# Edge histogram by source tile: compare tile numbers instead of raw source indices, and rebalance the split between the Vector and Scalar engines

A Trainium2 kernel in raw Bass, reviewed for correctness before it was run.

## The reference

~~~python
import numpy as np
import jax
import jax.numpy as jnp
def _softmax(x, axis=-1):
    return jax.nn.softmax(x, axis=axis)
def _gelu(x):
    return jax.nn.gelu(x, approximate=True)
def _silu(x):
    return jax.nn.silu(x)
def _sigmoid(x):
    return jax.nn.sigmoid(x)
def _layernorm(x, axis=-1, eps=1e-05):
    m = jnp.mean(x, axis=axis, keepdims=True)
    v = jnp.var(x, axis=axis, keepdims=True)
    return (x - m) / jnp.sqrt(v + eps)
def _scatter_add(tgt, idx, src, axis=0):
    return tgt.at[idx].add(src)
def _segment_sum(src, seg, n):
    return jax.ops.segment_sum(src, seg, n)
kernel_name = 'mk_gnn_ffn_d1_gnn_r8_0d09bc'
def setup_inputs(seed: int=0):
    np.random.seed(seed)
    _w = jnp.asarray
    def _rec_inputs():
        import jax
        import jax.numpy as jnp
        _gk = jax.random.key(seed)
        x = -0.000125 + 0.9999 * jax.random.normal(jax.random.fold_in(_gk, 1), (8192, 512), jnp.float32)
        src = jax.random.randint(jax.random.fold_in(_gk, 2), (131072,), 0, 8192, jnp.int32)
        dst = jax.random.randint(jax.random.fold_in(_gk, 3), (131072,), 0, 8192, jnp.int32)
        _o = jnp.argsort(dst, stable=True)
        src = src[_o]
        dst = dst[_o]
        edge_weight = jax.random.uniform(jax.random.fold_in(_gk, 12), (131072,), jnp.float32, 0.0, 0.999998)
        return (x, src, dst, edge_weight)
    x, src, dst, edge_weight = _rec_inputs()
    def _L0_gnn_setup():
        import jax, jax.numpy as jnp
        import numpy as np
        N_NODES = 8192
        N_EDGES = 65536
        FEAT_DIM = 512
        EMBED_DIM = 512
        key = jax.random.key(seed)
        k1, k2, k3, k4, k5 = jax.random.split(key, 5)
        x = jax.random.normal(k1, (N_NODES, FEAT_DIM), dtype=jnp.float32)
        limit = float(np.sqrt(6.0 / (EMBED_DIM + FEAT_DIM)))
        weight = jax.random.uniform(k2, (EMBED_DIM, FEAT_DIM), dtype=jnp.float32, minval=-limit, maxval=limit)
        row = jax.random.randint(k3, (N_EDGES,), 0, N_NODES, dtype=jnp.int64)
        col = jax.random.randint(k4, (N_EDGES,), 0, N_NODES, dtype=jnp.int64)
        vals = jax.random.uniform(k5, (N_EDGES,), dtype=jnp.float32)
        return {'x': x, 'weight': weight, 'row': row, 'col': col, 'vals': vals}
    _L0_gnn_all = _L0_gnn_setup()
    _L0_gnn_in = {k: v for k, v in _L0_gnn_all.items() if k in ('weight',)}
    del _L0_gnn_all
    def _L0_ffn_setup():
        import jax, jax.numpy as jnp
        import numpy as np
        MARK_AX = 0
        OP_MUL = 1
        OPCODE_BASE = 2
        ALU_LO, ALU_HI = (64, 80)
        AX_CARRY_LO, AX_CARRY_HI = (96, 112)
        OUTPUT_LO, OUTPUT_HI = (128, 144)
        NIB_A, NIB_B, RESULT, OP_START = (0, 1, 2, 3)
        GE_DIM = 160
        N_POS = 8
        N_LAYERS = 7
        OPCODE = 27
        def _decode_nibble(x16):
            return jnp.argmax(x16 > 0.5, axis=-1).astype(x16.dtype)
        key = jax.random.key(seed)
        k1, k2, k3 = jax.random.split(key, 3)
        x_bd = jax.random.uniform(k1, (4, 1024, 512), dtype=jnp.float32)
        W = jax.random.normal(k2, (N_LAYERS, GE_DIM, GE_DIM), dtype=jnp.float32) * 0.05
        b = jax.random.normal(k3, (N_LAYERS, GE_DIM), dtype=jnp.float32) * 0.01
        return {'x_bd': x_bd, 'W': W, 'b': b}
    _L0_ffn_all = _L0_ffn_setup()
    _L0_ffn_in = {k: v for k, v in _L0_ffn_all.items() if k in ('W', 'b')}
    del _L0_ffn_all
    return {'x': x, 'src': src, 'dst': dst, 'edge_weight': edge_weight, 'L0_gnn_weight': _L0_gnn_in['weight'], 'L0_ffn_W': _L0_ffn_in['W'], 'L0_ffn_b': _L0_ffn_in['b']}
def reference(x, src, dst, edge_weight, L0_gnn_weight, L0_ffn_W, L0_ffn_b):
    import jax
    import jax.numpy as jnp
    def _L0_gnn_ref(x, weight, row, col, vals):
        import jax, jax.numpy as jnp
        import numpy as np
        N_NODES = 8192
        N_EDGES = 65536
        FEAT_DIM = 512
        EMBED_DIM = 512
        h = jnp.einsum('nf,ef->ne', x, weight)
        msgs = vals[:, None] * h[col]
        out = jax.ops.segment_sum(msgs, row, num_segments=N_NODES)
        return out
    def _L0_ffn_ref(x_bd, W, b):
        import jax, jax.numpy as jnp
        import numpy as np
        MARK_AX = 0
        OP_MUL = 1
        OPCODE_BASE = 2
        ALU_LO, ALU_HI = (64, 80)
        AX_CARRY_LO, AX_CARRY_HI = (96, 112)
        OUTPUT_LO, OUTPUT_HI = (128, 144)
        NIB_A, NIB_B, RESULT, OP_START = (0, 1, 2, 3)
        GE_DIM = 160
        N_POS = 8
        N_LAYERS = 7
        OPCODE = 27
        def _decode_nibble(x16):
            return jnp.argmax(x16 > 0.5, axis=-1).astype(x16.dtype)
        B, S, D = x_bd.shape
        mask = (x_bd[..., MARK_AX] >= 0.5) & (x_bd[..., OP_MUL] >= 0.5)
        a_lo = _decode_nibble(x_bd[..., ALU_LO:ALU_LO + 16])
        a_hi = _decode_nibble(x_bd[..., ALU_HI:ALU_HI + 16])
        b_lo = _decode_nibble(x_bd[..., AX_CARRY_LO:AX_CARRY_LO + 16])
        b_hi = _decode_nibble(x_bd[..., AX_CARRY_HI:AX_CARRY_HI + 16])
        op_val = x_bd[..., OPCODE_BASE + OPCODE]
        x_ge = jnp.zeros((B, S, N_POS, GE_DIM), dtype=x_bd.dtype)
        x_ge = x_ge.at[..., 0, NIB_A].set(a_lo)
        x_ge = x_ge.at[..., 1, NIB_A].set(a_hi)
        x_ge = x_ge.at[..., 0, NIB_B].set(b_lo)
        x_ge = x_ge.at[..., 1, NIB_B].set(b_hi)
        x_ge = x_ge.at[..., :, OP_START + OPCODE].set(op_val[..., None])
        h = x_ge
        for i in range(N_LAYERS):
            h = jnp.einsum('bspd,ed->bspe', h, W[i]) + b[i]
            if i < N_LAYERS - 1:
                h = jax.nn.relu(h)
        res_lo = jnp.clip(jnp.round(h[..., 0, RESULT]), 0, 15).astype(jnp.int32)
        res_hi = jnp.clip(jnp.round(h[..., 1, RESULT]), 0, 15).astype(jnp.int32)
        m = mask[..., None].astype(x_bd.dtype)
        add_lo = 2.0 * jax.nn.one_hot(res_lo, 16, dtype=x_bd.dtype) * m
        add_hi = 2.0 * jax.nn.one_hot(res_hi, 16, dtype=x_bd.dtype) * m
        out = x_bd.at[..., OUTPUT_LO:OUTPUT_LO + 16].add(add_lo)
        out = out.at[..., OUTPUT_HI:OUTPUT_HI + 16].add(add_hi)
        return out
    x = x + _L0_gnn_ref(_layernorm(x, axis=-1), L0_gnn_weight, src, dst, edge_weight)
    x = x + _L0_ffn_ref(_layernorm(x, axis=-1)[None], L0_ffn_W, L0_ffn_b)[0]
    return x
_drawn_inputs = setup_inputs
def setup_inputs(seed=0):
    import zlib
    import numpy as np
    out = dict(_drawn_inputs(seed))
    spreads = {}
    factors = {}
    for name, (base, spread) in spreads.items():
        noise = np.random.default_rng([zlib.crc32(name.encode()), seed]).standard_normal(out[name].shape)
        drawn = base * np.exp(spread * noise) if base else spread * noise
        out[name] = jnp.asarray(drawn.astype(out[name].dtype))
    for name, factor in factors.items():
        out[name] = (out[name] * factor).astype(out[name].dtype)
    return out
~~~

## The kernel before

This version passed the check below.

Parts that the change does not touch are left out, as marked.

~~~python
from contextlib import ExitStack
import concourse.bass as bass
from concourse import mybir
F32 = mybir.dt.float32
F32R = mybir.dt.float32r
I32 = mybir.dt.int32
BF16 = mybir.dt.bfloat16
ALU = mybir.AluOpType
ACT = mybir.ActivationFunctionType
AX_X = mybir.AxisListType.X
def gnn_ffn(nc, x, src, dst, edge_weight, gnn_w, ffn_w, ffn_b, out):
    P = 128
    N, D = x.shape
    E = src.shape[0]
    T = N // P
    COLS = E // P
    CHUNKS = COLS + T
    SPLIT = 32
    BLK = 16
    ROWS = CHUNKS * P
    KD = D // P
    REC = 3
    Q = 8
    S_ITERS = COLS // (4 * Q)
    RING = 8
    ROUNDS = CHUNKS // RING
    FULL = COLS // RING
    PART = 4
    LAG = PART - 1
    AGG = 4
    LOADS = 8
    L, G = ffn_w.shape[0], ffn_w.shape[1]
    GH = G // 2
    GP = 96
    LH = L - 2
    NT = 4
    QUARTERS = 4
    QT = T // QUARTERS
    SLOTS = QT * P
    GROUPS = QT // NT
    NH = 8
    FIRST_PACK = 2
    GS = 256
    PASSES = SLOTS // GS
    MARK_AX, OP_MUL, OPVAL = 0, 1, 2 + 27
    IN_A, IN_B, IN_OP, RESULT = 0, 1, 3 + 27, 2
    NIB0, OUT0 = 64, 128
    EPS = 1e-5
    MAGIC = float(3 << 22)
    ZW = 136
    assert CHUNKS % (2 * BLK) == 0 and S_ITERS * 2 == T
    ctx = ExitStack()
    with ctx:
        def sb(name, shape, dt=F32):
            return ctx.enter_context(nc.sbuf_tensor(name, shape, dt))
        def sem(name):
            return ctx.enter_context(nc.semaphore(name))
        h_dram = nc.dram_tensor("h_rows", [N, D], F32, kind="Internal").ap()
        rec_dram = nc.dram_tensor("edge_records", [ROWS, REC], F32, kind="Internal").ap()
        x1 = sb("x1", [P, T, D])
        REGION = 12352
        region = sb("region", [P, REGION])
        at = [0]
        def carve(n, dt=F32):
            at[0] += n
            assert at[0] <= REGION, at[0]
            v = region[:, at[0] - n:at[0]]
            return v if dt == F32 else v.bitcast(dt)
        src_i = carve(COLS, I32)
        dst_i = carve(COLS, I32)
        weight = carve(COLS)
        tile_f = carve(COLS)
        local_i = carve(COLS, I32)
        w_load = carve(KD * D).rearrange("p (k f) -> p k f", k=KD)
        wT = carve(KD * D).rearrange("p (k f) -> p k f", k=KD)
        tail = carve(4 * D)
        xn = tail[:, 0:D]
        xnT = tail[:, D:2 * D].rearrange("p (k n) -> p k n", k=KD)
        h_out = tail[:, 2 * D:4 * D].rearrange("p (s f) -> p s f", s=2)
        junk = tail[:, 0:COLS].bitcast(BF16).rearrange("p (s t) -> p s t", s=2)
        junk_a = wT.rearrange("p k f -> p (k f)")[:, 0:COLS].bitcast(BF16).rearrange("p (s t) -> p s t", s=2)
        is_first = tail[0:T, 0:CHUNKS]
        iota_c = carve(CHUNKS)[0:T, :]
        src_f = h_out.rearrange("p s f -> p (s f)")
        tile_i = w_load.rearrange("p k f -> p (k f)")[:, 0:COLS].bitcast(I32)
        gathered = region[:, 0:RING * D].rearrange("p (s f) -> p s f", s=RING)
        hi = sb("hi", [P, PART, D], F32R)
        lo = sb("lo", [P, PART, D], F32R)
        onehot = sb("onehot", [P, PART, P], F32R)
        at[0] = 0
        slot_hot = carve(QT * P).rearrange("p (t n) -> p t n", t=QT)
        nib = carve(QT * 64).rearrange("p (t j) -> p t j", t=QT)
        hot = carve(NH * 2 * 16).rearrange("p (t s j) -> p t s j", t=NH, s=2)
        f_twice = carve(NH)
        f_both = carve(NH)
        f_both_i = carve(3 * NH, I32).rearrange("p (s t) -> p s t", s=3)
        f_pair = carve(2 * NH).rearrange("p (t s) -> p t s", t=NH)
        picks = carve(3 * QT).rearrange("p (t c) -> p t c", t=QT)
        mark_axis = carve(QT).rearrange("p (t c) -> p t c", t=QT)
        f_top = carve(QT * 4).rearrange("p (t g) -> p t g", t=QT)
        f_val = carve(QT * 4).rearrange("p (t g) -> p t g", t=QT)
        marked = carve(T)
        place = carve(T)
        all_sd = carve(T)
        all_rstd = carve(T)
        all_mean = carve(T)
        gain = carve(T)
        shift = carve(T)
        f_in = carve(T * 5).rearrange("p (t c) -> p t c", t=T)
        assert at[0] >= RING * D
        both = carve(SLOTS + P)
        packed = both[0:GP, :]
        f_res = both[GP:GP + 1, 0:4 * GS].rearrange("p (s n) -> p s n", s=2)
        answer = carve((SLOTS + P) // 2)[0:1, :].bitcast(BF16)
        all_fwT = carve(2 * LH * 2 * GP)[0:GP, :]
        fwT = all_fwT.rearrange("p (h l e) -> p h l e", h=2, l=LH)
        all_fw_in = carve(4 * GP)[0:GP, :]
        fw_in = all_fw_in.rearrange("p (s e) -> p s e", s=2)
        act_f = carve(4 * 2 * GS)[0:GP, :].rearrange("p (b h n) -> p b h n", b=2, h=2)
        fw_load = act_f.rearrange("p b h n -> p (b h n)")[0:GH, 0:2 * LH * G].rearrange("p (h l d) -> p h l d", h=2, l=LH)
        junk_b = carve(D // 2).bitcast(BF16)
        iota_t = sb("iota_t", [P, T])
        iota_p = sb("iota_p", [P, P])
        ident = sb("ident", [P, P])
        before = sb("before", [P, P])
        ones = sb("ones", [P, P])
        zeros = sb("zeros", [P, ZW])
        below = sb("below", [P, T + 1])
        count = sb("count", [P, T])
        counter = sb("counter", [P, 2, T])
        hit = sb("hit", [P, 2, T])
        tot_i = sb("tot_i", [T, 2], I32)
        n_chunks = sb("n_chunks", [T, 2])
        first = sb("first", [T, 1])
        first_diag = sb("first_diag", [T, T])
        flags = sb("flags", [1, CHUNKS + 8], I32)
        live = sb("live", [1, ROUNDS], I32)
        live_to = sb("live_to", [1, 1])
        rank_f = sb("rank_f", [P, 4 * Q])
        rank_i = sb("rank_i", [P, 4 * Q], I32)
        row_a = sb("row_a", [P, 4 * Q], I32)
# ... lines 142 to 152 left out
        all_sq = sb("all_sq", [P, T])
        threshold, sign_sum = all_sum, all_sq
        neg_mean = sb("neg_mean", [P, 1])
        upto = sb("upto", [1, QT + 1])
# ... lines 157 to 161 left out
        ones_b = sb("ones_b", [1, P], BF16)
        bias = sb("bias", [GP, 2, L - 1])
        fw_out = sb("fw_out", [GP, 2])
        b_out = sb("b_out", [1, 1])
        psum = ctx.enter_context(nc.psum_tensor("psum", [P, 8 * D], F32))
# ... lines 167 to 178 left out
        s_base = sem("group_bases")
        s_thr, s_sign = sem("thresholds_ready"), sem("signs_summed")
        s_isf = sem("is_first_ready")
        s_flagm = sem("flags_summed")
        s_flags = sem("flags_ready")
        s_wtr, s_wev = sem("w_transposed"), sem("w_evacuated")
        s_split = sem("edges_split")
        s_rank = sem("rank_steps")
        s_row = sem("rows_ready")
# ... lines 188 to 248 left out
        def normalise(eng, h):
# ... lines 250 to 256 left out
            eng.wait_ge(s_norm, 2 * h + 1)
            eng.tensor_tensor(picks, picks, wide(all_rstd, 3), ALU.mult)
            eng.tensor_tensor(nib, nib, wide(all_rstd, 64), ALU.mult).then_inc(s_norm, 1)
        @block.sync
        def _(sp):
            sp.dma_start(src_i, src.rearrange("(p t) -> p t", p=P)).then_inc(s_src, 16)
            sp.dma_start(dst_i, dst.rearrange("(p t) -> p t", p=P)).then_inc(s_dst, 16)
            sp.dma_start(weight, edge_weight.rearrange("(p t) -> p t", p=P)).then_inc(s_wt, 16)
            for i in range(LOADS):
# ... lines 266 to 271 left out
                sp.dma_start(x1[:, i * n:(i + 1) * n, :],
                             x[i * n * P:(i + 1) * n * P, :].rearrange("(t p) f -> p t f", p=P)).then_inc(s_x[i], 16)
            sp.wait_ge(s_split, 4)
            sp.dma_start(w_load, gnn_w.rearrange("(k p) f -> p k f", p=P)).then_inc(s_w, 16)
            with sp.Fori(0, S_ITERS) as it:
                for u in range(2):
                    sp.wait_ge(s_hev, it * 2 + (u + 1))
                    sp.dma_start(h_dram[bass.ds((it * 2 + u) * P, P), :], h_out[:, u, :]).then_inc(s_hst[u], 16)
            for q in range(4):
                sp.wait_ge(s_scat[q], 16 * Q * S_ITERS)
# ... lines 282 to 288 left out
            with nc.allow_non_contiguous_dma(reason="columns of the first layer, and the biases: a few hundred words"):
# ... lines 290 to 293 left out
                for h in range(2):
                    e = slice(h * GH, (h + 1) * GH)
                    sp.dma_start(bias[0:GH, h, :], ffn_b[0:L - 1, e].rearrange("l e -> e l")).then_inc(s_fb, 16)
                    sp.dma_start(fw_out[0:GH, h:h + 1], ffn_w[L - 1, RESULT:RESULT + 1, e].rearrange("a e -> e a")
                                 ).then_inc(s_fb, 16)
# ... lines 299 to 301 left out
            def load_block(it, u):
                sp.wait_ge(s_op, it * (2 * BLK) + (RING + (u - 1) * BLK))
                sp.dma_start(meta[:, u, :, :].rearrange("p k c -> p (k c)"),
                             rec_v[:, bass.ds(it * 2 + u, 1), :]).then_inc(s_meta[u], 16)
            with sp.Fori(1, COLS // (2 * BLK)) as it:
                for u in range(2):
                    load_block(it, u)
            with sp.Fori(COLS // (2 * BLK), CHUNKS // (2 * BLK)) as it:
                for u in range(2):
                    sp.reg_load(go, live[0:1, bass.ds(it * (2 * BLK // RING) + u * (BLK // RING), 1)])
# ... lines 312 to 327 left out
            sp.wait_ge(s_out, 16 * (QUARTERS + T // NH))
        @block.gpsimd
        def _(pool):
            pool.memset(zeros[:, :], 0.0).then_inc(s_const, 1)
            pool.iota(iota_t[:, :], [[1, T]], base=0, channel_multiplier=0,
                      allow_small_or_imprecise_dtypes=True).then_inc(s_const, 1)
            pool.iota(iota_p[:, :], [[1, P]], base=0, channel_multiplier=0,
                      allow_small_or_imprecise_dtypes=True).then_inc(s_const, 1)
            pool.iota(iota_c, [[1, CHUNKS]], base=0, channel_multiplier=0,
                      allow_small_or_imprecise_dtypes=True).then_inc(s_const, 1)
            pool.iota(rev[:, :], [[0, 4], [-1, 16]], base=16, channel_multiplier=0,
                      allow_small_or_imprecise_dtypes=True).then_inc(s_const, 1)
            pool.memset(ones[:, :], 1.0).then_inc(s_const, 1)
            pool.wait_ge(s_const, 6)
            pool.affine_select(out=before[:, :], in_=ones[:, :], compare_op=ALU.is_gt, fill=0.0, base=0,
                               pattern=[[1, P]], channel_multiplier=-1).then_inc(s_const, 1)
            pool.affine_select(out=ident[:, :], in_=ones[:, :], compare_op=ALU.is_equal, fill=0.0, base=0,
                               pattern=[[1, P]], channel_multiplier=-1).then_inc(s_const, 1)
            pool.wait_ge(s_fill, 16 * (ROWS * REC // P // ZW))
            quarters, quarters_too = counters(pool, "rows_wanted", "records_wanted")
            with pool.Fori(0, S_ITERS):
                for q in range(4):
                    wait_apart(pool, (s_row, quarters, 1), (s_rec, quarters_too, 1))
                    for j in range(q * Q, q * Q + Q):
                        pool.indirect_dma_start(rec_dram, bass.IndirectOffsetOnAxis(ap=row[:, j:j + 1], axis=0),
                                                rec[:, j, :], None).then_inc(s_scat[q], 16)
            for u in range(2):
                pool.wait_ge(s_hst[u], 16 * S_ITERS)
            pool.wait_ge(s_flags, 1)
            go, slots, *blocks = counters(pool, "pool_round_live", "slots_wanted", "even_block_wanted", "odd_block_wanted")
            def gather(u, r):
                for k in range(RING):
                    loaded = [(s_meta[u], blocks[u], 16)] if r == 0 and k == 0 else []
                    wait_apart(pool, (s_op, slots, 1), *loaded)
                    pool.indirect_dma_start(
                        gathered[:, k, :], None, h_dram,
                        bass.IndirectOffsetOnAxis(ap=meta[:, u, r * RING + k, 0:1].bitcast(I32), axis=0),
                    ).then_inc(s_gat[k], 16)
            with pool.Fori(0, COLS // (2 * BLK)):
                for u in range(2):
                    for r in range(BLK // RING):
                        gather(u, r)
            with pool.Fori(COLS // (2 * BLK), CHUNKS // (2 * BLK)) as it:
                for u in range(2):
                    for r in range(BLK // RING):
                        pool.reg_load(go, live[0:1, bass.ds(it * (2 * BLK // RING) + (u * (BLK // RING) + r), 1)])
                        with pool.If_ne(go, 0):
                            gather(u, r)
            for h in range(QUARTERS):
                pool.wait_ge(s_mark, h + 1)
                if h + 1 < QUARTERS:
                    normalise(pool, h + 1)
                for n in range(h * QT, (h + 1) * QT):
                    pool.tensor_scalar(x1[:, n, :], x1[:, n, :], gain[:, n:n + 1], shift[:, n:n + 1],
                                       ALU.mult, ALU.add).then_inc(s_y, 1)
        @block.scalar
        def _(act):
            act.wait_ge(s_split, 4)
            act.wait_ge(s_thr, 1)
            for b in range(SPLIT, T):
                if b >= SPLIT + 2:
                    act.wait_ge(s_sign, b - SPLIT - 1)
                act.activation(junk_a[:, b % 2, :], src_f, ACT.Sign, bias=threshold[:, b:b + 1],
                               accum_out=sign_sum[:, b:b + 1]).then_inc(s_sign, 1)
            act.wait_ge(s_sign, T - SPLIT)
            act.preload_act_table(ACT.Sqrt)
            act.wait_ge(s_split, 4)
            act.wait_ge(s_dst, 16)
            act.wait_ge(s_wt, 16)
            def sort_round(it):
                for u in range(2):
                    for q in (2 * u, 2 * u + 1):
                        at_least(act, s_scat[q], it * (16 * Q))
                        c = bass.ds((it * 4 + q) * Q, Q)
                        r = rec[:, q * Q:(q + 1) * Q, :]
                        act.activation(r[:, :, 0].bitcast(I32), dst_i[:, c], ACT.Copy)
                        act.activation(r[:, :, 1], local_i[:, c], ACT.Copy)
                        act.activation(r[:, :, 2], weight[:, c], ACT.Copy).then_inc(s_rec, 1)
                    if isinstance(it, int) and u == 0:
                        for k in range(KD):
                            act.wait_ge(s_wtr, k + 1)
                            act.activation(wT[:, k, :], bank(k), ACT.Copy).then_inc(s_wev, 1)
                    n = it * 2 + (u + 1)
                    act.wait_ge(s_var, n)
                    act.activation(sd[:, :], mv[:, 1:2], ACT.Sqrt, bias=eps[:, 0:1]).then_inc(s_sd, 1)
                    act.wait_ge(s_tr, n)
                    act.activation(xnT.rearrange("p k n -> p (k n)"), bank(4), ACT.Copy).then_inc(s_tev, 1)
                    act.wait_ge(s_mm, n)
                    at_least(act, s_hst[u], it * 16)
                    act.activation(h_out[:, u, :], bank(5), ACT.Copy).then_inc(s_hev, 1)
            sort_round(0)
            with act.Fori(1, S_ITERS) as it:
                sort_round(it)
            act.wait_ge(s_fwt, 1)
            for l in range(LH):
                for h in range(2):
                    last = act.activation(fwT[0:GH, h, l, :].rearrange("p (s e) -> p s e", s=2)[:, :, 0:GH],
                                          psum[0:GH, l * D + h * G:l * D + (h + 1) * G].rearrange("p (s e) -> p s e", s=2),
                                          ACT.Copy)
                last.then_inc(s_fwe, 1)
            go, tile, added, steps, summed = counters(act, "act_live", "tile", "tiles_added", "stat_steps", "all_summed")
            act.reg_mov(summed, PART)
            act.reg_mov(added, AGG)
            def add_tile():
                n = act.snap(tile, min_val=0, max_val=T - 1)
                a = x1[:, bass.ds(n, 1), :].rearrange("p a f -> p (a f)")
                act.activation(a, psum[:, bass.ds((n % AGG) * D, D)], ACT.Copy, accum_out=all_sum[:, bass.ds(n, 1)]
                               ).then_inc(s_aggfree, 1)
                wait_apart(act, (s_aggfree, added, 1))
                act.activation(neg_mean[:, :], all_sum[:, bass.ds(n, 1)], ACT.Copy, scale=-1.0 / D).then_inc(s_ev, 1)
                wait_apart(act, (s_ev, steps, 1))
                act.activation(junk_b, a, ACT.Square, bias=neg_mean[:, 0:1], accum_out=all_sq[:, bass.ds(n, 1)]
                               ).then_inc(s_ev, 1)
                act.reg_add(steps, steps, 1)
                act.reg_add(tile, tile, 1)
            mark = [ctx.enter_context(act.register(f"amark{k}")) for k in range(RING)]
            def one_round(it):
                act.reg_add(summed, summed, RING)
                act.reg_load(mark, flags[0:1, bass.ds(it * RING, RING)])
                for k in range(RING):
# ... lines 448 to 451 left out
                    act.activation(hi[:, k % PART, :], gathered[:, k, :], ACT.Copy,
                                   scale=w.rearrange("p a b -> p (a b)")).then_inc(s_hi, 1)
                    with act.If_ne(mark[k], 0):
                        add_tile()
            rounds(act, go, one_round)
            act.reg_load(mark[0:LAG], flags[0:1, CHUNKS:CHUNKS + LAG])
            act.wait_ge(s_const, 8)
            act.wait_ge(s_done, summed)
            for k in range(LAG):
                with act.If_ne(mark[k], 0):
                    add_tile()
            add_tile()
            act.wait_ge(s_ev, 2 * T)
            act.activation(all_sd[:, :], all_sq[:, :], ACT.Sqrt, bias=eps[:, 0:1], scale=1.0 / D).then_inc(s_alldev, 1)
            act.wait_ge(s_fb, 16 * 5)
            base = [ctx.enter_context(act.register(f"abase{i}")) for i in range(NT)]
            layers, = counters(act, "layers_wanted")
            def pack_tiles(h, g):
                act.wait_ge(s_place, h + 1)
                act.reg_load(base, starts[0:1, h, g * NT:(g + 1) * NT])
                act.wait_ge(s_pk, h * GROUPS + g + 1)
                for i in range(NT):
                    b = act.snap(base[i], min_val=0, max_val=SLOTS)
                    at_least(act, s_pke, h * QT + g * NT + i)
                    act.activation(packed[0:5, bass.ds(b, P)], bank(5 + 2 * (g % 2))[0:5, i * P:(i + 1) * P], ACT.Copy
                                   ).then_inc(s_pke, 1)
            def layers_of_pass(between):
                for l in range(L - 1):
                    act.reg_add(layers, layers, 1)
                    for e in range(2):
                        act.wait_ge(s_fs[e], layers)
                        act.activation(act_f[:, l % 2, e, :], bank(2 * (l % 2) + e)[0:GP, :], ACT.Relu,
                                       bias=bias[:, e, l:l + 1]).then_inc(s_fa[e], 1)
                    if l in between:
                        pack_tiles(*between[l])
            for g in range(GROUPS):
                pack_tiles(0, g)
            for h in range(QUARTERS):
                act.reg_load(go, active[0:1, h, 1:2])
                with act.If_ne(go, 0):
                    with act.Fori(1, PASSES) as g:
                        act.reg_load(go, active[0:1, h, bass.ds(g, 1)])
                        with act.If_ne(go, 0):
                            layers_of_pass({})
                layers_of_pass({FIRST_PACK + g: (h + 1, g) for g in range(GROUPS)} if h + 1 < QUARTERS else {})
        @block.vector
        def _(dve):
            steps = [0]
            def step(ins):
                steps[0] += 1
                ins.then_inc(s_v, 1)
                dve.wait_ge(s_v, steps[0])
            dve.memset(eps[:, :], EPS)
            dve.memset(below[:, 0:1], 0.0)
            dve.memset(below[:, T:T + 1], float(COLS))
            step(dve.memset(flags[:, :], 0))
            dve.wait_ge(s_src, 16)
            dve.tensor_copy(src_f, src_i).then_inc(s_split, 1)
            dve.tensor_scalar(tile_i, src_i, 7, None, ALU.arith_shift_right).then_inc(s_split, 1)
            dve.tensor_scalar(local_i, src_i, P - 1, None, ALU.bitwise_and).then_inc(s_split, 1)
            dve.wait_ge(s_split, 2)
            dve.tensor_copy(tile_f, tile_i).then_inc(s_split, 1)
            dve.wait_ge(s_const, 8)
            dve.tensor_scalar(threshold[:, :], iota_t[:, :], -float(P), 0.5, ALU.mult, ALU.add).then_inc(s_thr, 1)
            for b in range(1, SPLIT):
                if b >= 3:
                    dve.wait_ge(s_cnt, b - 2)
                dve.tensor_scalar(junk[:, b % 2, :], src_f, float(b * P), None, ALU.is_lt, ALU.add,
                                  accum_out=below[:, b:b + 1]).then_inc(s_cnt, 1)
            dve.wait_ge(s_sign, T - SPLIT)
            dve.tensor_scalar(below[:, SPLIT:T], sign_sum[:, SPLIT:T], -0.5, COLS / 2, ALU.mult, ALU.add).then_inc(s_cnt, 1)
            dve.wait_ge(s_cnt, SPLIT)
            dve.tensor_tensor(count[:, :], below[:, 1:T + 1], below[:, 0:T], ALU.subtract).then_inc(s_cnt, 1)
            dve.wait_ge(s_tot, 1)
            step(dve.tensor_scalar(tot_i[:, 0:1], bank(6)[0:T, 0:1], float(P - 1), None, ALU.add))
            step(dve.tensor_scalar(tot_i[:, 1:2], tot_i[:, 0:1], 7, None, ALU.arith_shift_right))
            dve.tensor_scalar(n_chunks[:, 0:1], tot_i[:, 1:2], 1.0, None, ALU.max).then_inc(s_nch, 1)
            dve.wait_ge(s_first, 1)
            step(dve.tensor_scalar(live_to[:, :], bank(6)[0:1, 128:129], float(LAG), None, ALU.add))
            dve.tensor_scalar(live[:, :], iota_c[0:1, 0:ROUNDS], float(RING), live_to[:, 0:1], ALU.mult, ALU.is_lt)
            step(dve.tensor_copy(first[:, :], bank(6)[0:T, 64:65]))
            dve.tensor_scalar(first_diag[:, :], ident[0:T, 0:T], first[:, 0:1], float(P),
                              ALU.mult, ALU.mult).then_inc(s_diag, 1)
            dve.tensor_scalar(is_first, iota_c, first[:, 0:1], None, ALU.is_equal).then_inc(s_isf, 1)
            dve.wait_ge(s_base, 1)
            step(dve.tensor_copy(counter[:, 0, :], bank(7)[:, 0:T]))
            dve.wait_ge(s_flagm, 1)
            dve.tensor_copy(flags[:, LAG + 1:CHUNKS + LAG], psum[0:1, 1:CHUNKS]).then_inc(s_flags, 1)
            dve.wait_ge(s_flags, 1)
            dve.wait_ge(s_split, 4)
            ln_wanted, = counters(dve, "ln_steps_wanted")
            def sort_round(it):
                for u in range(2):
                    for q in (2 * u, 2 * u + 1):
                        for j in range(Q):
                            a, b = j % 2, 1 - j % 2
                            t = tile_f[:, bass.ds(it * (4 * Q) + (q * Q + j), 1)]
                            at_least(dve, s_rank, it * (8 * Q) + 2 * (q * Q + j))
                            dve.scalar_tensor_tensor(hit[:, a, :], iota_t[:, :], t, counter[:, a, :], ALU.is_equal,
                                                     ALU.mult, accum_out=rank_f[:, q * Q + j:q * Q + j + 1]
                                                     ).then_inc(s_rank, 1)
                            dve.scalar_tensor_tensor(counter[:, b, :], iota_t[:, :], t, counter[:, a, :],
                                                     ALU.is_equal, ALU.add).then_inc(s_rank, 1)
                        s = slice(q * Q, (q + 1) * Q)
                        dve.wait_ge(s_rank, it * (8 * Q) + 2 * (q + 1) * Q)
                        base = (it * 4 + q) * 5
                        dve.tensor_copy(rank_i[:, s], rank_f[:, s]).then_inc(s_conv, 1)
                        dve.wait_ge(s_conv, base + 1)
                        dve.tensor_scalar(row_a[:, s], rank_i[:, s], P - 1, 4, ALU.bitwise_and,
                                          ALU.logical_shift_left).then_inc(s_conv, 1)
                        dve.tensor_scalar(row_b[:, s], rank_i[:, s], 7, BLK - 1, ALU.arith_shift_right,
                                          ALU.bitwise_and).then_inc(s_conv, 1)
                        dve.tensor_scalar(row_c[:, s], rank_i[:, s], ~(BLK * P - 1), None,
                                          ALU.bitwise_and).then_inc(s_conv, 1)
                        dve.wait_ge(s_conv, base + 4)
                        dve.tensor_tensor(row_a[:, s], row_a[:, s], row_b[:, s], ALU.bitwise_or).then_inc(s_conv, 1)
                        dve.wait_ge(s_conv, base + 5)
                        at_least(dve, s_scat[q], it * (16 * Q))
                        dve.tensor_tensor(row[:, s], row_a[:, s], row_c[:, s], ALU.bitwise_or).then_inc(s_row, 1)
                    n = it * 2 + u
                    if isinstance(it, int) and u == 0:
                        for i in range(LOADS):
                            dve.wait_ge(s_x[i], 16)
                    dve.bn_stats(stats[:, :], x1[:, bass.ds(n, 1), :].rearrange("p a f -> p (a f)")).then_inc(s_st, 1)
                    dve.reg_mov(ln_wanted, n * 2)
# ... lines 577 to 582 left out
                    dve.tensor_scalar(xn, x1[:, bass.ds(n, 1), :].rearrange("p a f -> p (a f)"), mv[:, 0:1],
                                      rstd[:, 0:1], ALU.subtract, ALU.mult).then_inc(s_xn, 1)
                    dve.wait_ge(s_xn, n + 1)
            sort_round(0)
# ... lines 587 to 593 left out
            dve.wait_ge(s_hst[1], 16 * S_ITERS)
            for cleared in (packed, answer, all_fwT, all_fw_in, bias.rearrange("p h l -> p (h l)"), fw_out[:, :]):
                dve.memset(cleared, 0.0).then_inc(s_fz, 1)
            go, = counters(dve, "dve_live")
            def one_round(it):
                for k in range(RING):
# ... lines 600 to 604 left out
                    dve.scalar_tensor_tensor(lo[:, k % PART, :], gathered[:, k, :], m[:, 2:3],
                                             hi[:, k % PART, :].bitcast(F32), ALU.mult, ALU.subtract)
                    dve.tensor_scalar(onehot[:, k % PART, :], iota_p[:, :], m[:, 1:2], None,
                                      ALU.is_equal).then_inc(s_op, 1)
            rounds(dve, go, one_round)
# ... lines 610 to 619 left out
            dve.wait_ge(s_alldev, 1)
            dve.tensor_scalar(all_mean[:, :], all_sum[:, :], 1.0 / D, None, ALU.mult)
            dve.reciprocal(all_rstd[:, :], all_sd[:, :]).then_inc(s_ev, 1)
            dve.wait_ge(s_ev, 2 * T + 1)
            dve.tensor_scalar(gain[:, :], all_rstd[:, :], 1.0, None, ALU.add).then_inc(s_gain, 1)
            dve.scalar_tensor_tensor(shift[:, :], all_mean[:, :], -1.0, all_rstd[:, :], ALU.mult, ALU.mult
                                     ).then_inc(s_gain, 1)
            dve.wait_ge(s_gain, 2)
# ... lines 628 to 632 left out
            def find_features(h):
                t = slice(h * QT, (h + 1) * QT)
                dve.wait_ge(s_norm, 2 * h + 2)
                dve.tensor_scalar(mark_axis, picks[:, :, 0:1], 0.5, None, ALU.is_ge)
                done(dve.scalar_tensor_tensor(nib, nib, 0.5, rev[:, :].unsqueeze(1).to_broadcast([P, QT, 64]),
                                              ALU.is_gt, ALU.mult))
                dve.scalar_tensor_tensor(marked[:, t].unsqueeze(2), picks[:, :, 1:2], 0.5, mark_axis, ALU.is_ge, ALU.mult)
                dve.tensor_copy(f_in[:, t, 4:5], picks[:, :, 2:3])
                done(dve.tensor_reduce(f_top, nib.rearrange("p t (g j) -> p t g j", g=4), AX_X, ALU.max))
                done(dve.tensor_scalar(f_val, f_top, -1.0, 16.0, ALU.mult, ALU.add))
                dve.scalar_tensor_tensor(f_in[:, t, 0:4], f_top, 0.0, f_val, ALU.is_gt, ALU.mult).then_inc(s_mark, 1)
                dve.wait_ge(s_mark, h + 1)
            def place_quarter(h):
                t = slice(h * QT, (h + 1) * QT)
                dve.wait_ge(s_rank2, h + 1)
                done(dve.scalar_tensor_tensor(place[:, t], bank(7)[:, 0:QT], 1.0, marked[:, t], ALU.add, ALU.mult))
                done(dve.tensor_scalar(place[:, t], place[:, t], -1.0, None, ALU.add))
                done(dve.tensor_tensor_scan(upto[:, 1:QT + 1], bank(7)[0:1, QT:2 * QT], zero_row[:, :], 0.0, ALU.add, ALU.add))
                done(dve.tensor_copy(starts[:, h, 0:QT + 1], upto[:, :]))
                done(dve.tensor_scalar(filled[:, :], upto[:, QT:QT + 1], 1.0 / GS, None, ALU.mult))
                dve.tensor_scalar(active[:, h, :], iota_p[0:1, 0:PASSES], filled[:, 0:1], None, ALU.is_lt
                                  ).then_inc(s_place, 1)
                dve.wait_ge(s_place, h + 1)
# ... lines 656 to 664 left out
            def answers(h):
                def one_pass(slots):
                    dve.reg_add(pass_no, pass_no, 1)
                    dve.wait_ge(s_res, pass_no)
                    again(dve.tensor_scalar(f_res[:, 0, :], bank(4)[0:1, :], b_out[:, 0:1], MAGIC, ALU.add, ALU.add))
                    again(dve.tensor_scalar(f_res[:, 1, :], f_res[:, 0, :], MAGIC, 0.0, ALU.subtract, ALU.max))
                    again(dve.tensor_scalar(f_res[:, 0, :], f_res[:, 1, :], 15.0, None, ALU.min))
                    again(dve.scalar_tensor_tensor(answer[:, slots], f_res[:, 0, GS:2 * GS], 16.0,
                                                   f_res[:, 0, 0:GS], ALU.mult, ALU.add))
                    dve.memset(f_res[:, 1, 0:1], 0.0).then_inc(s_rese, 1)
                dve.reg_load(go, active[0:1, h, 1:2])
# ... lines 676 to 682 left out
            def add_hots(h):
                for half in range(QT // NH):
                    k = h * (QT // NH) + half
                    t = slice(k * NH, (k + 1) * NH)
                    for g in range(NH // NT):
                        dve.wait_ge(s_sp, k * (NH // NT) + g + 1)
                        for i in range(NT):
                            n = k * NH + g * NT + i
                            last = dve.scalar_tensor_tensor(junk_b[:, i * P:(i + 1) * P], iota_p[:, :], place[:, n:n + 1],
                                                            bank(6)[:, i * P:(i + 1) * P], ALU.is_equal, ALU.mult,
                                                            accum_out=f_both[:, g * NT + i:g * NT + i + 1])
                        last.then_inc(s_spe, 1)
                    dve.wait_ge(s_spe, (k + 1) * (NH // NT))
                    done(dve.tensor_copy(f_both_i[:, 0, :], f_both[:, :]))
                    dve.tensor_scalar(f_both_i[:, 1, :], f_both_i[:, 0, :], 15, None, ALU.bitwise_and)
                    dve.tensor_scalar(f_twice[:, :], marked[:, t], 2.0, None, ALU.mult)
                    done(dve.tensor_scalar(f_both_i[:, 2, :], f_both_i[:, 0, :], 4, None, ALU.arith_shift_right))
                    done(dve.tensor_copy(f_pair.rearrange("p t s -> p s t"), f_both_i[:, 1:3, :]))
                    done(dve.tensor_tensor(hot.rearrange("p t s j -> p (t s) j"),
# ... lines 702 to 704 left out
                    done(dve.tensor_tensor(hot.rearrange("p t s j -> p t (s j)"), hot.rearrange("p t s j -> p t (s j)"),
                                           f_twice[:, :].unsqueeze(2).to_broadcast([P, NH, 32]), ALU.mult))
                    dve.wait_ge(s_y, (k + 1) * NH)
                    dve.tensor_tensor(x1[:, t, OUT0:OUT0 + 32], x1[:, t, OUT0:OUT0 + 32],
                                      hot.rearrange("p t s j -> p t (s j)"), ALU.add).then_inc(s_hot, 1)
                    dve.wait_ge(s_hot, k + 1)
            normalise(dve, 0)
# ... lines 712 to 726 left out
        def _(pe):
            pe.wait_ge(s_const, 8)
            pe.wait_ge(s_cnt, SPLIT + 1)
            pe.matmul(bank(6)[0:T, 0:1], count[:, :], ones[:, 0:1], start=True, stop=True).then_inc(s_tot, 1)
            pe.wait_ge(s_nch, 1)
# ... lines 732 to 856 left out
            for h in range(QUARTERS):
                pe.wait_ge(s_pke, (h + 1) * QT)
                pe.reg_load(go, active[0:1, h, 1:2])
                with pe.If_ne(go, 0):
                    with pe.Fori(1, PASSES) as g:
                        pe.reg_load(go, active[0:1, h, bass.ds(g, 1)])
                        with pe.If_ne(go, 0):
                            one_pass(bass.ds(g * GS, GS), lambda l: None)
                def between(l):
                    if l == 0 and h + 1 < QUARTERS:
# ... lines 867 to 874 left out
_INS = ["x", "src", "dst", "edge_weight", "L0_gnn_weight", "L0_ffn_W", "L0_ffn_b"]
def kernel(**inputs):
# ... lines 877 to 882 left out
    for name in _INS:
        a = _np.ascontiguousarray(inputs[name])
        arrays[f"in_{name}"] = a
        args.append(nc.dram_tensor(f"in_{name}", a.shape, _mybir.dt.from_np(a.dtype), kind="ExternalInput").ap())
    args.append(nc.dram_tensor("out_0", inputs["x"].shape, _mybir.dt.float32, kind="ExternalOutput").ap())
# ... lines 888 to 891 left out
~~~

## The change

The kernel counts, per partition, how many edges have a source node below each 128-node tile boundary. The change compares tile numbers (0 to 63) instead of raw source indices. This lets the Vector engine read a compact bf16 copy, `tile_b`, while the Scalar engine reads the fp32 `tile_f` that the sort needs anyway. With the Vector comparisons expected to be cheaper, `SPLIT` moves from 32 to 42, so Vector takes 41 thresholds and Scalar 22. The Sign table is also preloaded while the Scalar engine is still waiting for its data.

~~~diff
--- before.py
+++ after.py
@@ -14,9 +14,9 @@
     E = src.shape[0]
     T = N // P
     COLS = E // P
     CHUNKS = COLS + T
-    SPLIT = 32
+    SPLIT = 42
     BLK = 16
     ROWS = CHUNKS * P
     KD = D // P
     REC = 3
@@ -80,9 +80,9 @@
         junk = tail[:, 0:COLS].bitcast(BF16).rearrange("p (s t) -> p s t", s=2)
         junk_a = wT.rearrange("p k f -> p (k f)")[:, 0:COLS].bitcast(BF16).rearrange("p (s t) -> p s t", s=2)
         is_first = tail[0:T, 0:CHUNKS]
         iota_c = carve(CHUNKS)[0:T, :]
-        src_f = h_out.rearrange("p s f -> p (s f)")
+        tile_b = h_out.rearrange("p s f -> p (s f)")[:, 0:COLS // 2].bitcast(BF16)
         tile_i = w_load.rearrange("p k f -> p (k f)")[:, 0:COLS].bitcast(I32)
         gathered = region[:, 0:RING * D].rearrange("p (s f) -> p s f", s=RING)
         hi = sb("hi", [P, PART, D], F32R)
         lo = sb("lo", [P, PART, D], F32R)
@@ -381,14 +381,15 @@
                     pool.tensor_scalar(x1[:, n, :], x1[:, n, :], gain[:, n:n + 1], shift[:, n:n + 1],
                                        ALU.mult, ALU.add).then_inc(s_y, 1)
         @block.scalar
         def _(act):
+            act.preload_act_table(ACT.Sign)
             act.wait_ge(s_split, 4)
             act.wait_ge(s_thr, 1)
             for b in range(SPLIT, T):
                 if b >= SPLIT + 2:
                     act.wait_ge(s_sign, b - SPLIT - 1)
-                act.activation(junk_a[:, b % 2, :], src_f, ACT.Sign, bias=threshold[:, b:b + 1],
+                act.activation(junk_a[:, b % 2, :], tile_f, ACT.Sign, bias=threshold[:, b:b + 1],
                                accum_out=sign_sum[:, b:b + 1]).then_inc(s_sign, 1)
             act.wait_ge(s_sign, T - SPLIT)
             act.preload_act_table(ACT.Sqrt)
             act.wait_ge(s_split, 4)
@@ -505,19 +506,19 @@
             dve.memset(below[:, 0:1], 0.0)
             dve.memset(below[:, T:T + 1], float(COLS))
             step(dve.memset(flags[:, :], 0))
             dve.wait_ge(s_src, 16)
-            dve.tensor_copy(src_f, src_i).then_inc(s_split, 1)
             dve.tensor_scalar(tile_i, src_i, 7, None, ALU.arith_shift_right).then_inc(s_split, 1)
+            dve.wait_ge(s_split, 1)
+            dve.tensor_copy(tile_f, tile_i).then_inc(s_split, 1)
+            dve.tensor_copy(tile_b, tile_i).then_inc(s_split, 1)
             dve.tensor_scalar(local_i, src_i, P - 1, None, ALU.bitwise_and).then_inc(s_split, 1)
-            dve.wait_ge(s_split, 2)
-            dve.tensor_copy(tile_f, tile_i).then_inc(s_split, 1)
             dve.wait_ge(s_const, 8)
-            dve.tensor_scalar(threshold[:, :], iota_t[:, :], -float(P), 0.5, ALU.mult, ALU.add).then_inc(s_thr, 1)
+            dve.tensor_scalar(threshold[:, :], iota_t[:, :], -1.0, 0.5, ALU.mult, ALU.add).then_inc(s_thr, 1)
             for b in range(1, SPLIT):
                 if b >= 3:
                     dve.wait_ge(s_cnt, b - 2)
-                dve.tensor_scalar(junk[:, b % 2, :], src_f, float(b * P), None, ALU.is_lt, ALU.add,
+                dve.tensor_scalar(junk[:, b % 2, :], tile_b, float(b), None, ALU.is_lt, ALU.add,
                                   accum_out=below[:, b:b + 1]).then_inc(s_cnt, 1)
             dve.wait_ge(s_sign, T - SPLIT)
             dve.tensor_scalar(below[:, SPLIT:T], sign_sum[:, SPLIT:T], -0.5, COLS / 2, ALU.mult, ALU.add).then_inc(s_cnt, 1)
             dve.wait_ge(s_cnt, SPLIT)
~~~

## The check

The check is the build for the chip, then a run in the instruction-level simulator with its race detector on. The run must end, and the outputs must be finite and agree with the reference within bounds. The ways it can end:

A. it passes
B. a data race: two accesses to the same memory (SBUF, PSUM or DRAM) that nothing orders, a PSUM bank conflict among them
C. a semaphore race: a wait that different increments can meet, or an increment or clear that is not ordered with a wait and can change what the wait sees
D. deadlock or hang: instructions wait on each other for ever, whether the build finds the cycle, the simulator stops, or the run times out
E. NaN or inf turns up in an output or on the way
F. wrong values: finite, but they differ from the reference by more than the check allows
G. a read of memory that was never written or still holds another tile's data, or an access out of bounds
H. the build refuses the kernel: no space, an operand or instruction that the hardware rules do not allow, or a check of the builder such as low-precision accumulation
I. the chip stops the program with an error

## The review, before the run

**Order of `tile_b` (highest risk).** `tile_b` is written on the Vector queue by `dve.tensor_copy(tile_b, tile_i).then_inc(s_split, 1)`, which brings `s_split` to 3. Its only reader is the loop op `dve.tensor_scalar(junk[:, b % 2, :], tile_b, float(b), ...)` on the same engine.

The waits on the Vector queue from that write to the first read are these:
- `dve.wait_ge(s_const, 8)` is fed only by Pool's memsets, iotas and affine_selects, and none of those waits on Vector.
- The guard `if b >= 3: dve.wait_ge(s_cnt, b - 2)` does not run for b = 1 or b = 2.

So the reads at b = 1 and b = 2 follow the write only in program order. At b = 3 the wait `s_cnt >= 1` shows that b = 1 has finished, and by in-order completion the copy too. The next `s_split` wait on Vector is `dve.wait_ge(s_split, 4)` before the sort, which is far too late.

The earlier version did order its operand. `src_f` raised `s_split` to 1, and `dve.wait_ge(s_split, 2)` stood before the loop. The new `dve.wait_ge(s_split, 1)` covers only `tile_i`.

**Does same-engine order count?** The kernel behaves throughout as if it does not.
- `step` waits on its own increment.
- The `s_conv` chain waits at `base + 1`, `base + 4` and `base + 5`.
- The `junk` reuse waits on `b - 2` although another Vector op lies between the two writes.

The Trainium skill's VectorE page says the drain after a Vector op does not make a same-engine read-after-write safe. It also reports that one intervening op removed the stale read in measurement. Here `local_i` and `threshold` lie between, so silicon may return correct values. A detector that orders accesses by semaphores would still report the pair.

**Other uses of `s_split`.** There are four increments: `tile_i` 1, `tile_f` 2, `tile_b` 3, `local_i` 4.
- Both copies of `tile_i` wait for 1: safe.
- Scalar waits for 4 before reading `tile_f` and later `local_i`: safe.
- SP waits for 4 before loading `w_load` over `tile_i`; both readers of `tile_i` have finished by then: safe.
- The sort's wait for 4 covers `tile_f`: safe.

**Counts.** b = 1..41 gives 41 increments of `s_cnt`, and the `below[:, SPLIT:T]` op makes 42, which meets `wait_ge(s_cnt, SPLIT)`. `count` makes 43, which meets PE's `SPLIT + 1`. Scalar raises `s_sign` 22 times, and both waits after the loops ask for `T - SPLIT` = 22. Nothing can hang.

**Aliasing.** `tile_b` takes words 1024–1535 of `tail`, and `junk` takes 0–1023, so they are disjoint. `is_first` covers words 0–1087 and overlaps 64 words of `tile_b`. It is written after `wait_ge(s_cnt, SPLIT)`, when every read of `tile_b` is done. Scalar's `h_out` writes come behind `s_mm`, later still. `junk_a` in `wT` is unchanged and is guarded by `s_sign`.

**Numerics.** Tile numbers up to 63 are exact in bf16. `src < 128*b` is equivalent to `tile < b`. Sign(tile − b + 0.5) never sees zero, so its sum is 1024 − 2·below, and `-0.5, COLS / 2` recovers `below` exactly. Accumulators stay fp32.

**Build.** 512 fp32 words bitcast to 1024 bf16, matching `tile_i`'s width. `preload_act_table` was already used for Sqrt. `src_f` has no remaining use in the visible code.

**Least trusted place.** The first two trips of the `tile_b` comparison loop, where a wait on `s_split` of at least 3 is missing.

Chances: A 0.12, B 0.80, C 0.01, D 0.01, E 0.01, F 0.01, G 0.02, H 0.02, I 0.00.

Forecast: B

## The result

The version failed with a data race.

~~~text
RaceCondition: Single-core race (core 0)
READ(region) without proper synchronization with prior op WRITE(region) which is DVE instruction #7, but this READ is only synchronized with DVE instructions through #5.
Prior Instruction I-3279 : DVE TensorCopy out=[dt.bfloat16@region_set+20480:[[24704, 128], [1, 1024]]] in=[dt.int32@region_set+5120:[[12352, 128], [1, 1024]]]  update:S[edges_split]++1
Current Instruction I-3283 : DVE TensorScalarPtr out=[dt.bfloat16@region_set+19456:[[24704, 128], [1, 1024]], dt.float32@below_set+1:[[65, 128], [1, 1]]] in=[dt.bfloat16@region_set+20480:[[24704, 128], [1, 1024]], 1] op0=AluOpType.is_lt reverse0=False op1=AluOpType.add reverse1=False apply_transpose=False is_tensor_scalar_addr=False is_scalar_tensor_tensor=False is_tensor_tensor_scan=False negate_second_output=False  update:S[counted]++1
~~~

## The repair

A later version passed the same check. Against the failing version:

~~~diff
--- before.py
+++ after.py
@@ -508,18 +508,19 @@
             step(dve.memset(flags[:, :], 0))
             dve.wait_ge(s_src, 16)
             dve.tensor_scalar(tile_i, src_i, 7, None, ALU.arith_shift_right).then_inc(s_split, 1)
             dve.wait_ge(s_split, 1)
             dve.tensor_copy(tile_f, tile_i).then_inc(s_split, 1)
             dve.tensor_copy(tile_b, tile_i).then_inc(s_split, 1)
             dve.tensor_scalar(local_i, src_i, P - 1, None, ALU.bitwise_and).then_inc(s_split, 1)
             dve.wait_ge(s_const, 8)
             dve.tensor_scalar(threshold[:, :], iota_t[:, :], -1.0, 0.5, ALU.mult, ALU.add).then_inc(s_thr, 1)
+            dve.wait_ge(s_split, 4)
             for b in range(1, SPLIT):
                 if b >= 3:
                     dve.wait_ge(s_cnt, b - 2)
                 dve.tensor_scalar(junk[:, b % 2, :], tile_b, float(b), None, ALU.is_lt, ALU.add,
                                   accum_out=below[:, b:b + 1]).then_inc(s_cnt, 1)
             dve.wait_ge(s_sign, T - SPLIT)
             dve.tensor_scalar(below[:, SPLIT:T], sign_sum[:, SPLIT:T], -0.5, COLS / 2, ALU.mult, ALU.add).then_inc(s_cnt, 1)
             dve.wait_ge(s_cnt, SPLIT)
             dve.tensor_tensor(count[:, :], below[:, 1:T + 1], below[:, 0:T], ALU.subtract).then_inc(s_cnt, 1)
~~~

## Why

The change gives the Vector engine's counting loop a new operand and drops the wait that covered the old one.

In the passing version the loop read `src_f`. The write `dve.tensor_copy(src_f, src_i).then_inc(s_split, 1)` was the first of the `s_split` increments, and `dve.wait_ge(s_split, 2)` stood between it and the loop.

In the failing version the loop reads `tile_b`. The write `dve.tensor_copy(tile_b, tile_i).then_inc(s_split, 1)` is the third increment. The only `s_split` wait before the loop is `dve.wait_ge(s_split, 1)`, placed before both copies so that they can read `tile_i`. It says nothing about the copies themselves.

The other wait on the way, `dve.wait_ge(s_const, 8)`, counts Pool's work. The loop's own guard, `if b >= 3: dve.wait_ge(s_cnt, b - 2)`, does not run on the first two trips.

The numbers in the message fit this exactly. Counting Vector instructions from one and leaving out the waits:
- The four memsets (`eps`, the two on `below`, and `flags`) are #1 to #4.
- The shift into `tile_i` is #5.
- The copy to `tile_f` is #6.
- The copy to `tile_b` is #7.

The tool says the write is "DVE instruction #7" and that the read "is only synchronized with DVE instructions through #5". Number 5 is the `tile_i` shift, which is what `dve.wait_ge(s_split, 1)` proves.

The addresses agree as well. Five carves of 1024 words and two of 2048 put `tail` at word 9216. `tile_b` starts at `tail` word 1024, which is word 10240, or bf16 element 20480. The message shows that element both as the output of the copy and as the input of the comparison. The comparison also writes `below_set+1`, which is `below[:, 1:2]`, so this is the first trip, b = 1.

The repair is one added line, `dve.wait_ge(s_split, 4)`, after the `threshold` op and before the loop. There are exactly four `s_split` increments: `tile_i`, `tile_f`, `tile_b` and `local_i`. The value 4 therefore means that all four ops, the `tile_b` copy among them, have completed. All four stand earlier on the same queue, unconditionally, so the new wait cannot block for ever. It covers every trip of the loop, b = 2 included.

This cures the fault: the read now waits for the completion of the write. It does not merely quiet the checker.

The rest of the change has no part in the failure. `SPLIT = 42`, the Sign preload, Scalar's move to `tile_f`, the new thresholds and the overlay of `tile_b` on `h_out` all remain in the version that passed.

Two things are not settled. A wait for 3 would also reach the copy's increment if Vector's increments arrive in order, but that was not run. The report stops at the first conflict, so it does not show whether b = 2 would have been reported separately.

## On a chip

Nothing shown proves harm on silicon. The Trainium skill's VectorE page says a Vector op's drain does not make a same-engine read-after-write safe, but it measured stale reads between consecutive ops and saw them vanish with one op in between. Here the `local_i` and `threshold` ops stand between the copy and the first read, so the values would probably be right, though only that measurement supports it.

## The review in hindsight

The review was right in both cause and letter. The deciding step was listing every wait on the Vector queue between the `tile_b` copy and its first read and asking what each one proves: "The new `dve.wait_ge(s_split, 1)` covers only `tile_i`." It then saw that the `s_cnt` guard is skipped for b = 1 and b = 2, and compared this with the earlier version, where `dve.wait_ge(s_split, 2)` covered `src_f`.

It also kept the chip and the check apart. It granted that silicon might return correct values because two ops intervene, and still forecast a report because the kernel waits on its own increments elsewhere. The tool named the first of the two trips it pointed at. The aliasing, the counts and the numerics that it closed as safe are all unchanged in the version that passed.

## What to carry to other kernels

When a loop's operand is replaced by a buffer written at a different place in the increment sequence, recount which wait covers the new write. A wait placed to protect the input of a copy does not protect its output. Check the first trips of a software-pipelined loop separately, because a guard such as `if b >= 3` leaves them without the ordering that later trips get. Here program order on one Vector queue did not satisfy the race detector for a read of an earlier op's output, even with other ops in between.
